# A change to a kernel

A Trainium2 kernel in Tile. Each change is traced through the code before it is run; then its result is given, and at the end why.

## The inputs

The reference program's inputs, by name, type and shape:

~~~text
L0_attn_x: float32 [16, 256, 128]
L0_attn_gamma: float32 [1, 1, 128]
L0_attn_beta: float32 [1, 1, 128]
L0_attn_w_qkv: float32 [128, 384]
L0_attn_w_out: float32 [128, 128]
L0_attn_b_out: float32 [128]
L0_ffn_gate_w: float32 [8, 128]
L0_ffn_w1: float32 [8, 128, 128]
L0_ffn_w2: float32 [8, 128, 128]
L0_ffn_w3: float32 [8, 128, 128]
L0_ffn_sw1: float32 [128, 128]
L0_ffn_sw2: float32 [128, 128]
L0_ffn_sw3: float32 [128, 128]
L0_ffn_expert_bias: float32 [8]
L1_attn_Wq: float32 [128, 1024]
L1_attn_Wk: float32 [128, 1024]
L1_attn_Wv: float32 [128, 1024]
L1_attn_Wo: float32 [1024, 128]
L1_attn_Kq: float32 [16, 64, 64]
L1_attn_Kk: float32 [16, 64, 64]
L1_ffn_Wqkv: float32 [6, 128, 3072]
L1_ffn_q_scale: float32 [6, 64]
L1_ffn_k_scale: float32 [6, 64]
L1_ffn_Wo: float32 [6, 1024, 128]
L1_ffn_ln_g: float32 [6, 128]
L1_ffn_ln_b: float32 [6, 128]
L1_ffn_W1: float32 [6, 128, 682]
L1_ffn_b1: float32 [6, 682]
L1_ffn_W2: float32 [6, 341, 128]
L1_ffn_b2: float32 [6, 128]
~~~

## The kernel

This version passes the check below. Parts that the changes do not touch are left out, as marked.

~~~python
import heapq
from contextlib import ExitStack
from functools import partial
from itertools import zip_longest
import concourse.bass as bass
import concourse.tile as tile
from concourse import mybir
from concourse._compat import with_exitstack
F32 = mybir.dt.float32
I32 = mybir.dt.int32
AF = mybir.ActivationFunctionType
ALU = mybir.AluOpType
AX = mybir.AxisListType
PSUM = bass.MemoryType.PSUM
P = 128
NSEQ = 16
SEQ = 256
TPS = SEQ // P
SPU = 2
NU = NSEQ // SPU
TPU = SPU * TPS
UT = SPU * SEQ
DEPTH = 6
HEADS = 16
DH = 64
WIN = 32
QB = 64
KB = QB + WIN
XW = WIN + SEQ + 1
NB = P // WIN
AHEAD = 3
NEXP = 8
INNER = HEADS * DH
DI = 341
FCH = [(0, 128), (128, 128), (256, 85)]
EPS = 1e-5
FEPS = 1e-12
class Buf:
    def __init__(self, kind):
        self.kind, self.left, self.t, self.slot = kind, 0, None, None
class Step:
    def __init__(self, eng, work, fn, after, takes, uses, rank, table, count):
        self.eng, self.work, self.fn, self.rank = eng, work, fn, rank
        self.count = count
        self.takes, self.uses, self.table = takes, uses, table
        self.next, self.wait = [], 0
        for b in (*takes, *uses):
            b.left += 1
        for s in after:
            s.next.append(self)
            self.wait += 1
class Plan:
    LAG = {"pe": 0.25, "act": 0.15, "dve": 0.12, "pool": 0.15, "sp": 2.0}
    SWITCH = 1.3
    BLOCK, SPAN = 256, 3.6
    def __init__(self, slots):
        self.slots, self.steps, self.tick = slots, [], 0
        self.free = {k: list(range(len(v))) for k, v in slots.items()}
    def step(self, eng, work, fn, after=(), takes=(), uses=(), rank=0, table=None, count=0):
        after = [a for a in after if a is not None]
        s = Step(eng, work, fn, after, takes, uses, rank, table, count)
        self.steps.append(s)
        return s
# ... lines 64 to 79 left out
    def _give(self, b):
        if b.kind != "bank":
            self.free[b.kind].append(b.slot)
            return
        p, h = b.slot
        half = self.free["half"]
        if (p, 1 - h) in half:
            half.remove((p, 1 - h))
            self.free["pair"].append(p)
        else:
            half.append(b.slot)
# ... lines 91 to 177 left out
    def _dense(self, s, now, past, events):
        room = self.BLOCK - s.count
        for t, c in reversed(past):
            room -= c
            if room < 0:
                wait = t + self.SPAN - s.work
                if wait > now + 1e-6:
                    self.unique -= 1
                    heapq.heappush(events, (wait, self.unique, None))
                    return True
                return False
        return False
    def _fits(self, kinds, k):
        want = kinds.count(k)
        if k == "bank":
            return want <= len(self.free["half"]) + 2 * len(self.free["pair"])
        return want <= len(self.free[k])
class Part:
    pass
def interleave(parts):
    for _ in zip_longest(*parts):
        pass
@with_exitstack
def tile_kernel(ctx: ExitStack, tc: tile.TileContext, a: dict, out: bass.AP):
    nc = tc.nc
    pe, act, dve, pool, sp = nc.tensor, nc.scalar, nc.vector, nc.gpsimd, nc.sync
    const = ctx.enter_context(tc.tile_pool(name="const", bufs=1))
    res = ctx.enter_context(tc.tile_pool(name="res", bufs=1))
    small = ctx.enter_context(tc.tile_pool(name="small", bufs=4))
    def load(pl, shape, src, name, **kw):
        t = pl.tile(shape, F32, name=name, tag=name, **kw)
        sp.dma_start(out=t, in_=src)
        return t
    def load_bc(pl, n, src, name, **kw):
        t = pl.tile([P, n], F32, name=name, tag=name, **kw)
        sp.dma_start(out=t, in_=src.partition_broadcast(P))
        return t
    ident = load(const, [P, P], a["c_ident"], "ident")
    nhalf = const.tile([P, 1], F32, name="nhalf")
    pool.memset(nhalf, -0.5)
    ones_mean = const.tile([P, P], F32, name="ones_mean")
    pool.memset(ones_mean, 1.0 / P)
    def bc(ap, shape, axis):
        return ap.unsqueeze(axis).to_broadcast(shape)
    def rsqrt(o, i, n):
        pool.tensor_tensor(o, i, nhalf.to_broadcast([P, n]), ALU.pow)
    def layernorm(dst, src, n):
        st = small.tile([P, n, 6], F32, name="ln_st", tag=f"ln_st{n}")
        mv = small.tile([P, n, 2], F32, name="ln_mv", tag=f"ln_mv{n}")
        ve = small.tile([P, n], F32, name="ln_ve", tag=f"ln_ve{n}")
        rs = small.tile([P, n], F32, name="ln_rs", tag=f"ln_rs{n}")
# ... lines 229 to 233 left out
        for j in range(n):
            dve.tensor_scalar(
                dst[:, j, :], src[:, j, :], mv[:, j, 0:1], rs[:, j : j + 1],
                ALU.subtract, ALU.mult,
            )
    def transpose4(ps, src, n):
        for j in range(n):
            pe.transpose(ps[:, j * P : (j + 1) * P], src[:, j, :], ident)
    def unit_dram(t, u):
        return t[u * SPU : (u + 1) * SPU].rearrange("s (t p) d -> p (s t) d", p=P)
    dr = ctx.enter_context(tc.tile_pool(name="dr", bufs=1, space=bass.MemoryType.DRAM))
    keep = [dr.tile([P, UT], F32, name=f"keep{u}", tag=f"keep{u}") for u in range(NU)]
    xs = [
        res.tile([P, SPU, XW], F32, name=f"xs{u}", tag=f"xs{u}") for u in range(NU)
    ]
    for u in range(NU):
        pool.memset(xs[u][:, :, 0 : WIN + 1], 0.0)
    wp = ctx.enter_context(tc.tile_pool(name="wp", bufs=1))
    def load_attn_weights(wp, i):
        w = {}
        w["qkv"] = wp.tile([P, 2 * INNER], F32, name="d_wqkv", tag="d_wqkv")
        sp.dma_start(out=w["qkv"], in_=a["L1_ffn_Wqkv"][i][:, : 2 * INNER])
        w["vo"] = wp.tile([P, HEADS, P], F32, name="d_wvo", tag="d_wvo")
        w["sc"] = load_bc(wp, 4 * DH, a["qk_scale"][i], "d_sc")
        return w
    def load_ffn_weights(wp, i):
        w = {}
        w["1"] = load(wp, [P, 2 * DI], a["L1_ffn_W1"][i], "d_w1")
        w["2"] = wp.tile([P, 3, P], F32, name="d_w2")
        sp.dma_start(
            out=w["2"][:, 0:2, :],
            in_=a["L1_ffn_W2"][i, 0:256].rearrange("(c p) d -> p c d", p=P),
        )
        sp.dma_start(out=w["2"][:85, 2, :], in_=a["L1_ffn_W2"][i, 256:DI])
        w["b"] = load(wp, [P, 9], a["d_bias"][i], "d_bias")
        return w
    abc = ctx.enter_context(ExitStack())
    xres = abc.enter_context(tc.tile_pool(name="xres", bufs=1))
    xu = [xres.tile([P, TPU, P], F32, name=f"xu{u}", tag=f"xu{u}") for u in range(NU)]
    with ExitStack() as st:
        wa = st.enter_context(tc.tile_pool(name="wa", bufs=1))
        sa = st.enter_context(tc.tile_pool(name="sa", bufs=2))
        pa = st.enter_context(tc.tile_pool(name="pa", bufs=8, space=PSUM))
        def ps():
            return pa.tile([P, 512], F32, name="pa_t", tag="pa")
        xin = []
        def load_x(u):
            t = sa.tile([P, TPU, P], F32, name="xin", bufs=3)
            sp.dma_start(out=t, in_=unit_dram(a["L0_attn_x"], u))
            xin.append(t)
# ... lines 284 to 291 left out
        for u in range(NU):
# ... lines 293 to 295 left out
            xn = sa.tile([P, TPU, P], F32, name="a_xn")
# ... lines 297 to 299 left out
            xnT = sa.tile([P, UT], F32, name="a_xnT")
            act.activation(xnT, pt, AF.Identity, bias=gb[:, 1:2], scale=gb[:, 0:1])
            pk = ps()
            pe.matmul(pk, lhsT=wqkv[:, P : 2 * P], rhs=xnT, start=True, stop=True)
            mk = small.tile([P, SPU], F32, name="a_mk")
# ... lines 305 to 307 left out
            ek = sa.tile([P, UT], F32, name="a_ek")
            sk = small.tile([P, SPU], F32, name="a_sk")
            for s in range(SPU):
                c = slice(s * SEQ, (s + 1) * SEQ)
                act.activation(
                    ek[:, c], pk[:, c], AF.Exp, bias=mk[:, s : s + 1],
                    accum_out=sk[:, s : s + 1],
                )
            rk = small.tile([P, SPU], F32, name="a_rk")
# ... lines 317 to 319 left out
            qT = sa.tile([P, UT], F32, name="a_qT")
# ... lines 321 to 327 left out
            v4 = sa.tile([P, TPU, P], F32, name="a_v4")
# ... lines 329 to 331 left out
            ek4 = sa.tile([P, TPU, P], F32, name="a_ek4")
            act.copy(ek4.rearrange("p j d -> p (j d)"), pe_k)
            pc = ps()
            cx = sa.tile([P, SPU, P], F32, name="a_cx")
# ... lines 336 to 342 left out
            for s in range(SPU):
                dve.scalar_tensor_tensor(
                    cx[:, s, :], pc[:, s * P : (s + 1) * P], rk[:, s : s + 1], bd,
                    ALU.mult, ALU.mult,
                )
            po = ps()
# ... lines 349 to 351 left out
            oT = sa.tile([P, UT], F32, name="a_oT")
# ... lines 353 to 359 left out
            y4 = sa.tile([P, TPU, P], F32, name="a_y4")
            dve.tensor_tensor(
                y4, py.rearrange("p (j d) -> p j d", d=P), bc(bo, [P, TPU, P], 1), ALU.add
            )
            dve.scalar_tensor_tensor(y4, x4, 2.0, y4, ALU.mult, ALU.add)
            layernorm(xu[u], y4, TPU)
    with ExitStack() as st:
        wb = st.enter_context(tc.tile_pool(name="wb", bufs=1))
        sb = st.enter_context(tc.tile_pool(name="sb", bufs=3))
        pb = st.enter_context(tc.tile_pool(name="pb", bufs=8, space=PSUM))
        NE1 = NEXP + 1
        def ps():
            return pb.tile([P, 512], F32, name="pb_t", tag="pb")
# ... lines 373 to 378 left out
        for u in range(NU):
# ... lines 380 to 382 left out
            xt = sb.tile([P, UT], F32, name="b_xT")
# ... lines 384 to 390 left out
            sc = sb.tile([P, TPU, NEXP], F32, name="b_sc")
# ... lines 392 to 394 left out
            bs = sb.tile([P, TPU, NEXP], F32, name="b_bs")
            dve.tensor_tensor(bs, sc, bc(eb, [P, TPU, NEXP], 1), ALU.add)
            sh = [P, TPU, NEXP, NEXP]
            gt = sb.tile(sh, F32, name="b_gt")
            eq = sb.tile(sh, F32, name="b_eq")
            dve.tensor_tensor(gt, bc(bs, sh, 2), bc(bs, sh, 3), ALU.is_gt)
            dve.tensor_tensor(eq, bc(bs, sh, 2), bc(bs, sh, 3), ALU.is_equal)
            eqf = eq.rearrange("p j a b -> p j (a b)")
            dve.tensor_tensor(eqf, eqf, bc(lt, [P, TPU, NEXP * NEXP], 1), ALU.mult)
            dve.tensor_tensor(gt, gt, eq, ALU.add)
            rank = sb.tile([P, TPU, NEXP], F32, name="b_rank")
            dve.tensor_reduce(rank, gt, AX.X, ALU.add)
            s1 = sb.tile([P, TPU, NE1], F32, name="b_s1")
            pool.memset(s1[:, :, NEXP:NE1], 1.0)
            dve.scalar_tensor_tensor(
                s1[:, :, 0:NEXP], rank, 1.5, sc, ALU.is_lt, ALU.mult
            )
            s2 = sb.tile([P, TPU, NE1], F32, name="b_s2")
            dve.tensor_tensor(s2, s1, s1, ALU.mult)
            r4 = sb.tile([P, TPU, P], F32, name="b_r4")
            for j in range(TPU):
                py = ps()
                xj = xt[:, j * P : (j + 1) * P]
                for g in range(3):
# ... lines 419 to 426 left out
                    h = sb.tile([P, 3, P], F32, name="b_h")
                    for k in range(3):
                        e = e0 + k
                        act.activation(
                            h[:, k, :], p1[:, k * P : (k + 1) * P], AF.Silu,
                            scale=s1[:, j, e : e + 1],
                        )
                    for k in range(3):
                        e = e0 + k
                        dve.scalar_tensor_tensor(
                            h[:, k, :], p3[:, k * P : (k + 1) * P], s2[:, j, e : e + 1],
                            h[:, k, :], ALU.mult, ALU.mult,
                        )
                    ph = ps()
                    transpose4(ph, h, 3)
                    hT = sb.tile([P, 3 * P], F32, name="b_hT")
# ... lines 443 to 451 left out
    with ExitStack() as st:
        wc = st.enter_context(tc.tile_pool(name="wc", bufs=1))
        wf = {}
        for nm in ("q", "k"):
            wf[nm] = wc.tile([P, INNER], F32, name=f"c_wf{nm}", tag=f"c_wf{nm}")
        with ExitStack() as pre:
            sp_ = pre.enter_context(tc.tile_pool(name="c_pre", bufs=1))
            pp_ = pre.enter_context(tc.tile_pool(name="c_pps", bufs=2, space=PSUM))
            for nm in ("q", "k"):
                wT = load(sp_, [P, 8, P], a[f"c_w{nm}T"], f"c_w{nm}T")
                kb = sp_.tile([P, 8, P], F32, name=f"c_kb{nm}", tag=f"c_kb{nm}")
                pool.memset(kb, 0.0)
                for h2 in range(2):
                    sl = slice(h2 * DH, (h2 + 1) * DH)
                    sp.dma_start(out=kb[sl, :, sl], in_=a[f"c_K{nm}"][h2])
                for hf in range(2):
                    pw = pp_.tile([P, 512], F32, name="c_pw")
                    for c in range(4):
# ... lines 470 to 472 left out
                        )
                    act.copy(wf[nm][:, hf * 512 : (hf + 1) * 512], pw)
        wv = load(wc, [P, INNER], a["L1_attn_Wv"], "c_wv")
        wo = load(
# ... lines 477 to 479 left out
        sc_ = st.enter_context(tc.tile_pool(name="sc", bufs=2))
        pf_ = st.enter_context(tc.tile_pool(name="pf", bufs=2, space=PSUM))
        pt_ = st.enter_context(tc.tile_pool(name="pt", bufs=2, space=PSUM))
        po_ = st.enter_context(tc.tile_pool(name="po", bufs=1, space=PSUM))
        def ps2():
            return pf_.tile([P, 1024], F32, name="pf_t", tag="pf")
        def ps1():
            return pt_.tile([P, 512], F32, name="pt_t", tag="pt")
        def features(q):
            q.va = sc_.tile([P, TPS, HEADS, DH + 1], F32, name="c_va")
            pool.memset(q.va[:, :, :, DH : DH + 1], 1.0)
            q.fT = {}
            fs = [P, HEADS, DH]
            for t in range(TPS):
                xj = q.xt[:, (q.s * TPS + t) * P : (q.s * TPS + t + 1) * P]
# ... lines 495 to 499 left out
                for nm in ("q", "k"):
                    pf = ps2()
                    for hf in range(2):
                        c = slice(hf * 512, (hf + 1) * 512)
                        pe.matmul(pf[:, c], lhsT=xj, rhs=wf[nm][:, c], start=True, stop=True)
                    f3 = pf.rearrange("p (h f) -> p h f", f=DH)
                    mx = sc_.tile([P, HEADS], F32, name="c_mx")
                    mn = sc_.tile([P, HEADS], F32, name="c_mn")
                    dve.tensor_reduce(mx, f3, AX.X, ALU.max)
                    dve.tensor_reduce(mn, f3, AX.X, ALU.min)
                    e = sc_.tile([P, HEADS, 2, DH], F32, name="c_e")
                    dve.tensor_tensor(e[:, :, 0, :], f3, bc(mx, fs, 2), ALU.subtract)
                    dve.tensor_tensor(e[:, :, 1, :], bc(mn, fs, 2), f3, ALU.subtract)
                    ef = e.rearrange("p h g f -> p (h g f)")
                    act.activation(ef, ef, AF.Exp)
                    sm = sc_.tile([P, 2 * HEADS], F32, name="c_sm")
                    e3 = e.rearrange("p h g f -> p (h g) f")
                    dve.tensor_reduce(sm, e3, AX.X, ALU.add)
                    dve.reciprocal(sm, sm)
                    pool.tensor_tensor(e3, e3, bc(sm, [P, 2 * HEADS, DH], 2), ALU.mult)
                    for g in range(4):
                        if t == 0:
                            q.fT[nm, g] = sc_.tile(
                                [P, 4, SEQ], F32, name=f"c_fT{nm}{g}", tag=f"c_fT{nm}", bufs=8
                            )
                        pz = ps1()
                        for k in range(4):
                            pe.transpose(
                                pz[:, k * P : (k + 1) * P],
                                e[:, 4 * g + k, :, :].rearrange("p g f -> p (g f)"), ident,
                            )
                        dve.tensor_scalar(
                            q.fT[nm, g][:, :, t * P : (t + 1) * P],
                            pz.rearrange("p (h n) -> p h n", n=P), FEPS, None, ALU.max,
                        )
                    yield
        def combine(q):
            y = sc_.tile([P, TPS, HEADS, DH], F32, name="c_y", bufs=1)
            for g in range(4):
                po = po_.tile([P, 2, 512], F32, name="c_po")
                for k in range(4):
                    h = 4 * g + k
                    qf, kf = q.fT["q", g][:, k, :], q.fT["k", g][:, k, :]
                    pA = ps1()
                    pe.matmul(pA[:, 0:SEQ], lhsT=kf[:, 0:P], rhs=qf, start=True, stop=True)
                    pe.matmul(
                        pA[:, SEQ : SEQ + P], lhsT=kf[:, P:SEQ], rhs=qf[:, P:SEQ],
                        start=True, stop=True,
                    )
                    A = sc_.tile([P, 3 * P], F32, name="c_A", bufs=3)
                    dve.tensor_tensor(A, pA[:, : 3 * P], tri, ALU.mult)
                    c = slice(k * (DH + 1), (k + 1) * (DH + 1))
                    pe.matmul(
                        po[:, 0, c], lhsT=A[:, 0:P], rhs=q.va[:, 0, h, :],
                        start=True, stop=True,
                    )
                    pe.matmul(
                        po[:, 1, c], lhsT=A[:, P : 2 * P], rhs=q.va[:, 0, h, :],
                        start=True, stop=False,
                    )
                    pe.matmul(
                        po[:, 1, c], lhsT=A[:, 2 * P : 3 * P], rhs=q.va[:, 1, h, :],
                        start=False, stop=True,
                    )
                o4 = po[:, :, : 4 * (DH + 1)].rearrange("p t (k d) -> p t k d", d=DH + 1)
                z = sc_.tile([P, TPS, 4], F32, name="c_z")
                dve.tensor_scalar(z, o4[:, :, :, DH], FEPS, None, ALU.add)
                dve.reciprocal(z, z)
                dve.tensor_tensor(
                    y[:, :, 4 * g : 4 * g + 4, :], o4[:, :, :, 0:DH],
                    bc(z, [P, TPS, 4, DH], 3), ALU.mult,
                )
                yield
            for t in range(TPS):
                j = q.s * TPS + t
                yT = sc_.tile([P, 8, P], F32, name="c_yT")
                yt = y[:, t, :, :].rearrange("p h d -> p (h d)")
                for hf in range(2):
                    pz = ps1()
                    for k in range(4):
                        c = 4 * hf + k
                        pe.transpose(
                            pz[:, k * P : (k + 1) * P], yt[:, c * P : (c + 1) * P], ident
                        )
                    act.copy(yT[:, 4 * hf : 4 * hf + 4, :].rearrange("p c n -> p (c n)"), pz)
                pr = ps1()
                for c in range(8):
                    pe.matmul(
                        pr[:, :P], lhsT=yT[:, c, :], rhs=wo[:, c, :],
                        start=(c == 0), stop=(c == 7),
                    )
                dve.tensor_tensor(q.r4[:, j, :], pr[:, :P], xu[q.u][:, j, :], ALU.add)
            if q.s == SPU - 1:
                layernorm(xu[q.u], q.r4, TPU)
                px = ps1()
                transpose4(px, xu[q.u], TPU)
                for h2 in range(2):
                    hp = slice(h2 * DH, (h2 + 1) * DH)
                    act.copy(
                        xs[q.u][hp, :, WIN + h2 : WIN + h2 + SEQ],
                        px[hp, :].rearrange("p (s n) -> p s n", s=SPU),
                    )
                sp.dma_start(out=keep[q.u], in_=xu[q.u].rearrange("p j d -> p (j d)"))
            yield
        before = None
        for u in range(NU):
            px = ps1()
            transpose4(px, xu[u], TPU)
            xt = sc_.tile([P, UT], F32, name="c_xT")
            act.copy(xt, px)
            r4 = sc_.tile([P, TPU, P], F32, name="c_r4")
            for s in range(SPU):
                q = Part()
                q.u, q.s, q.xt, q.r4 = u, s, xt, r4
                interleave([features(q)] if before is None else [combine(before), features(q)])
                before = q
        interleave([combine(before)])
    abc.close()
    with ExitStack() as st:
        wps = [wp, st.enter_context(tc.tile_pool(name="wp2", bufs=1))]
        wps = [wp, st.enter_context(tc.tile_pool(name="wp2", bufs=1))]
        cd = st.enter_context(tc.tile_pool(name="cd", bufs=1))
        sd = st.enter_context(tc.tile_pool(name="sd", bufs=3))
        pp = st.enter_context(tc.tile_pool(name="pp", bufs=1, space=PSUM))
        def several(pl, n, shape, name):
            return [pl.tile(shape, F32, name=f"{name}{k}", tag=f"{name}{k}") for k in range(n)]
        win = cd.tile([P, TPS, 2 * WIN], F32, name="d_win")
        for b in range(NB):
            r = slice(b * WIN, (b + 1) * WIN)
            o = (b % 2) * WIN
            sp.dma_start(out=win[r], in_=a["c_win"][r, :, o : o + 2 * WIN])
        rope = load(cd, [P, 2, TPS, 2 * DH], a["c_rope"], "d_rope")
        hs = [P, HEADS, DH]
        slots = {
            "pair": several(pp, 4, [P, 1024], "pp"),
            "kT": several(cd, 2, [P, 8, WIN + SEQ], "d_kT"),
            "qT": several(cd, 3, [P, 8, P], "d_qT"),
            "xw": several(cd, 2, [P, TPS * NB, P], "d_xw"),
            "sq": several(cd, 2, hs, "d_sq"),
            "t1": several(cd, 4, hs, "d_t1"),
            "t2": several(cd, 2, hs, "d_t2"),
            "e": several(cd, 2, [P, 8, 2, 2 * WIN], "d_e"),
            "eT": several(cd, 2, [P, 8, P], "d_eT"),
            "zT": several(cd, 2, [P, SEQ // QB, HEADS, QB], "d_zT"),
            "wj": several(cd, 1, [P, 3, 512], "d_wj"),
            "xc": several(cd, 1, [P, TPU, P], "f_xc"),
            "xn": several(cd, 1, [P, UT], "f_xn"),
            "h": several(cd, 4, [P, UT], "f_h"),
        }
        for kT in slots["kT"]:
            pool.memset(kT[:, :, 0:WIN], 0.0)
        plan = Plan(slots)
        step = plan.step
        def heads(ap):
            return ap.rearrange("p (h d) -> p h d", d=DH)
        def swapped(ap):
            return ap.rearrange("p (h x d) -> p h x d", x=2, d=DH // 2)[:, :, ::-1, :]
        def inv_norm(x, n):
            dve.tensor_scalar(x, x, 1e-24, None, ALU.max)
            y = sd.tile([P, n], F32, name="d_ny")
            t = sd.tile([P, n], F32, name="d_nt")
            dve.tensor_scalar(
                y.bitcast(I32), x.bitcast(I32), -0.5, 1597463007.0, ALU.mult, ALU.add
            )
            for _ in range(3):
                dve.tensor_tensor(t, y, y, ALU.mult)
                dve.scalar_tensor_tensor(t, t, -0.5, x, ALU.mult, ALU.mult)
                dve.scalar_tensor_tensor(y, t, 1.5, y, ALU.add, ALU.mult)
            return y
        def projections(q, t):
            rank = q.rank + t
            xj = q.x[:, WIN + t * P : WIN + (t + 1) * P]
            o = Part()
            t1s, adds, reds = [], [], []
            def product(qk, pj):
                for hf in range(2):
                    c = qk * INNER + hf * 512
                    pe.matmul(
                        pj.t[:, hf * 512 : (hf + 1) * 512], lhsT=xj,
                        rhs=q.w["qkv"][:, c : c + 512], start=True, stop=True,
                    )
            def first(qk, pj, t1):
                cc = slice(qk * DH, (qk + 1) * DH)
                dve.tensor_tensor(
                    t1.t, heads(pj.t), bc(q.lay.tab[:, 0, t, cc], hs, 1), ALU.mult
                )
            def second(qk, pj, t2):
                cc = slice(qk * DH, (qk + 1) * DH)
                h4 = [P, HEADS, 2, DH // 2]
                dve.tensor_tensor(
                    t2.t.rearrange("p h (x d) -> p h x d", x=2), swapped(pj.t),
                    bc(q.lay.tab[:, 1, t, cc].rearrange("p (x d) -> p x d", x=2), h4, 1),
                    ALU.mult,
                )
            def squares(qk, sq):
                if qk == 0:
                    o.ss = sd.tile([P, 2, HEADS], F32, name="d_ss")
                dve.tensor_reduce(o.ss[:, qk, :], sq.t, AX.X, ALU.add)
            def norms():
                o.rn = inv_norm(o.ss.rearrange("p g h -> p (g h)"), 2 * HEADS)
            def scale(qk, t1):
                pool.tensor_tensor(
                    t1.t, t1.t, bc(o.rn[:, qk * HEADS : (qk + 1) * HEADS], hs, 2), ALU.mult
                )
            def turn(t1, pz):
                for c in range(8):
                    pe.transpose(
                        pz.t[:, c * P : (c + 1) * P],
                        t1.t[:, 2 * c : 2 * c + 2, :].rearrange("p h d -> p (h d)"), ident,
                    )
            def put(dst, off, pz):
                act.copy(
                    dst.t[:, :, off : off + P], pz.t.rearrange("p (c n) -> p c n", n=P)
                )
            for qk in range(2):
                pj, sq, t1, t2 = Buf("pair"), Buf("sq"), Buf("t1"), Buf("t2")
                mm = step(
                    "pe", 1.76, partial(product, qk, pj), [*q.ready, *q.loaded, q.gate(t)],
                    [pj, t1], rank=rank, count=8,
                )
                s = step(
                    "act", 0.97,
                    lambda sq=sq, pj=pj: act.activation(sq.t, heads(pj.t), AF.Square),
                    [mm], [sq], [pj], rank,
                )
                a1 = step("dve", 1.14, partial(first, qk, pj, t1), [mm, q.tabbed], [], [pj, t1], rank)
                a2 = step("dve", 1.14, partial(second, qk, pj, t2), [mm, q.tabbed], [t2], [pj], rank)
                reds.append(step("dve", 1.14, partial(squares, qk, sq), [s, *reds], [], [sq], rank))
                adds.append(
                    step(
                        "pool", 2.35,
                        lambda t1=t1, t2=t2: pool.tensor_tensor(t1.t, t1.t, t2.t, ALU.add),
                        [a1, a2], [], [t1, t2], rank,
                    )
                )
                t1s.append(t1)
            nm = step("dve", 2.5, norms, reds, rank=rank)
            if t == 0:
                q.kT = Buf("kT")
            qT = Buf("qT")
            o.done = []
            for qk in range(2):
                dst, off = (q.kT, WIN + t * P) if qk else (qT, 0)
                pz = Buf("pair")
                m = step("pool", 1.9, partial(scale, qk, t1s[qk]), [nm, adds[qk]], [], [t1s[qk]], rank)
                tn = step("pe", 0.88, partial(turn, t1s[qk], pz), [m], [pz], [t1s[qk]], rank, count=16)
                new = [dst] if (qk == 0 or t == 0) else []
                o.done.append(
                    step(
                        "act", 0.97, partial(put, dst, off, pz), [tn], new,
                        [pz] + ([] if new else [dst]), rank,
                    )
                )
            q.turned.append(o.done[1])
            o.qT = qT
            q.tiles.append(o)
        def windows(q):
            pz, rank = Buf("pair"), q.rank
            def spread():
                x = q.x
                src = bass.AP(x.tensor, x.offset, [x.ap[0], [WIN, TPS * NB], [0, 2], [1, 2 * WIN]])
                act.copy(
                    xd.t.rearrange("p h d -> p (h d)").rearrange(
                        "p (b a k) -> p b a k", a=2, k=2 * WIN
                    ),
                    src,
                )
            def turn():
                for b in range(TPS * NB):
                    pe.transpose(
                        pz.t[:, b * P : (b + 1) * P],
                        xd.t.rearrange("p h d -> p (h d)")[:, b * P : (b + 1) * P], ident,
                    )
            xd, q.xw = Buf("sq"), Buf("xw")
            begun = every[q.n - 1].soft[0] if q.n else None
            dp = step("act", 0.97, spread, [*q.ready, begun], [xd, q.xw, pz], [], rank)
            tn = step("pe", 0.88, turn, [dp], [], [xd, pz], rank, count=16)
            q.spread = step(
                "act", 0.97,
                lambda: act.copy(q.xw.t.rearrange("p b d -> p (b d)"), pz.t), [tn], [], [pz, q.xw], rank,
            )
        def attention(q, t):
            rank = q.rank + t
            o = q.tiles[t]
            qT, kT = o.qT, q.kT
            pS, e, eT = Buf("pair"), Buf("e"), Buf("eT")
            def scores(g):
                for c in (2 * g, 2 * g + 1):
                    for par in range(2):
                        r = slice(par * DH, (par + 1) * DH)
                        s0 = par * 512 + c * 2 * WIN
                        for b in range(NB):
                            k0 = t * P + b * WIN
                            pe.matmul(
                                pS.t[b * WIN : (b + 1) * WIN, s0 : s0 + 2 * WIN],
                                lhsT=qT.t[r, c, b * WIN : (b + 1) * WIN],
                                rhs=kT.t[r, c, k0 : k0 + 2 * WIN],
                                start=True, stop=True,
                            )
            def mask():
                dve.tensor_tensor(
                    e.t.rearrange("p c a k -> p a c k"),
                    pS.t.rearrange("p (a c k) -> p a c k", a=2, k=2 * WIN),
                    win[:, t, :].unsqueeze(1).unsqueeze(1).to_broadcast([P, 2, 8, 2 * WIN]),
                    ALU.add,
                )
            def each():
                return e.t.rearrange("p c a k -> p (c a) k")
            es = [P, HEADS, 2 * WIN]
            def top():
                o.m = sd.tile([P, HEADS], F32, name="d_m")
                dve.tensor_reduce(o.m, each(), AX.X, ALU.max)
            def below():
                pool.tensor_tensor(each(), each(), bc(o.m, es, 2), ALU.subtract)
            def exps():
                ef = e.t.rearrange("p c a k -> p (c a k)")
                act.activation(ef, ef, AF.Exp)
            def total():
                o.z = sd.tile([P, HEADS], F32, name="d_z")
                dve.tensor_reduce(o.z, each(), AX.X, ALU.add)
                dve.reciprocal(o.z, o.z)
            def divide():
                pool.tensor_tensor(each(), each(), bc(o.z, es, 2), ALU.mult)
            def turn(pz):
                for c in range(8):
                    pe.transpose(
                        pz.t[:, c * P : (c + 1) * P],
                        e.t[:, c, :, :].rearrange("p a k -> p (a k)"), ident,
                    )
            def mix(g, pz):
                for j in range(2):
                    b = 2 * g + j
                    for par in range(2):
                        r = slice(par * DH, (par + 1) * DH)
                        pe.matmul(
                            pz.t[:, par * 512 : (par + 1) * 512].rearrange(
                                "p (c n) -> p c n", n=QB
                            )[:, :, j * WIN : (j + 1) * WIN],
                            lhsT=q.xw.t[r, t * NB + b, :],
                            rhs=eT.t[r, :, b * WIN : (b + 1) * WIN], start=True, stop=True,
                        )
            def put(g, pz):
                act.copy(q.zT.t[:, 2 * t + g, :, :].rearrange("p h n -> p (h n)"), pz.t)
            sc = []
            for g in range(4):
                sc.append(
                    step(
                        "pe", 0.48, partial(scores, g), [o.done[0], *q.turned[: t + 1], *sc[-1:]],
                        [] if g else [pS], [qT, kT] + ([pS] if g else []), rank, count=64,
                    )
                )
            mk = step("dve", 1.15, mask, sc, [e], [pS], rank)
            tp = step("dve", 1.15, top, [mk], [], [e], rank)
            be = step("pool", 1.95, below, [tp], [], [e], rank)
            ex = step("act", 1.0, exps, [be], [], [e], rank, ("exp", 0))
            q.soft.append(tp)
            sm = step("dve", 1.35, total, [ex], [], [e], rank)
            dv = step("pool", 1.95, divide, [sm], [], [e], rank)
            pz = Buf("pair")
            te = step("pe", 0.88, partial(turn, pz), [dv], [pz], [e], rank, count=16)
            pe_ = step(
                "act", 0.97,
                lambda: act.copy(eT.t.rearrange("p c n -> p (c n)"), pz.t), [te], [eT], [pz], rank,
            )
            if t == 0:
                q.zT = Buf("zT")
            for g in range(2):
                pz2 = Buf("pair")
                new = [q.zT] if t == 0 and g == 0 else []
                mx = step(
                    "pe", 0.95, partial(mix, g, pz2), [pe_, q.spread, *q.mixed[:1]], [pz2, *new],
                    [eT, q.xw] + ([] if new else [q.zT]), rank, count=16,
                )
                q.mixed.append(mx)
                q.outs.append(
                    step("act", 0.97, partial(put, g, pz2), [mx], [], [pz2, q.zT], rank)
                )
        def output(q):
            pr = Buf("bank")
            def product():
                for h in range(HEADS):
                    pe.matmul(
                        pr.t[:, :SEQ], lhsT=q.w["vo"][:, h, :], rhs=q.zT.t[:, :, h, :],
                        start=(h == 0), stop=(h == HEADS - 1),
                    )
            def add():
                for h2 in range(2):
                    hp = slice(h2 * DH, (h2 + 1) * DH)
                    xo = q.x[hp, WIN + h2 : WIN + h2 + SEQ]
                    dve.tensor_tensor(xo, pr.t[hp, :SEQ], xo, ALU.add)
            rank = q.rank + 1
            mm = step("pe", 6.9, product, [*q.outs, *q.lay.joined], [pr], [q.zT], rank, count=64)
            return step("dve", 0.9, add, [mm], [], [pr], rank)
        def join(i, lay, after, rank):
            wv = a["L1_ffn_Wqkv"][i][:, 2 * INNER :]
            wo = a["L1_ffn_Wo"][i].rearrange("(c p) d -> p c d", p=P)
            def fetch(g, b):
                sp.dma_start(out=b.t[:, 0, :], in_=wv[:, g * 512 : (g + 1) * 512])
                sp.dma_start(
                    out=b.t[:, 1, :].rearrange("p (c d) -> p c d", d=P),
                    in_=wo[:, 4 * g : 4 * g + 4, :],
                )
            def turn(b, pz):
                for c in range(4):
                    pe.transpose(
                        pz.t[:, c * P : (c + 1) * P], b.t[:, 0, c * P : (c + 1) * P], ident
                    )
            def product(b, pz):
                for c in range(4):
                    for par in range(2):
                        r = slice(par * DH, (par + 1) * DH)
                        h = 4 * par + c
                        pe.matmul(
                            pz.t[:, h * P : (h + 1) * P], lhsT=b.t[r, 2, c * P : (c + 1) * P],
                            rhs=b.t[r, 1, c * P : (c + 1) * P], start=True, stop=True,
                        )
            def put(g, pz):
                act.copy(
                    lay.w["vo"].rearrange("p (a c) d -> p a c d", a=2)[:, :, 4 * g : 4 * g + 4, :],
                    pz.t.rearrange("p (a c d) -> p a c d", a=2, d=P),
                )
            for g in range(2):
                b, pz, pt = Buf("wj"), Buf("pair"), Buf("bank")
                ld = step("sp", 2.0, partial(fetch, g, b), after, [b], [], rank)
                tn = step("pe", 0.45, partial(turn, b, pt), [ld], [pt], [b], rank, count=8)
                cp = step(
                    "act", 0.55, lambda b=b, pt=pt: act.copy(b.t[:, 2, :], pt.t), [tn], [], [b, pt], rank
                )
                pm = step("pe", 1.0, partial(product, b, pz), [cp], [pz], [b], rank, count=32)
                lay.joined.append(step("act", 0.97, partial(put, g, pz), [pm], [], [pz], rank))
        def feed_forward(u, w, after, loaded, rank):
            x = xs[u]
            px, pn, po = Buf("bank"), Buf("bank"), Buf("bank")
            xc, xn = Buf("xc"), Buf("xn")
            gates, firsts, hs_ = [], [], []
            o = Part()
            def turn():
                for s in range(SPU):
                    for t in range(TPS):
                        j = s * TPS + t
                        pe.transpose(
                            px.t[:, j * P : (j + 1) * P],
                            x[:, s, WIN + t * P : WIN + (t + 1) * P], ident,
                        )
            def stats():
                o.mv = sd.tile([P, TPU, 2], F32, name="f_mv")
                stt = sd.tile([P, TPU, 6], F32, name="f_st")
                o.ve = sd.tile([P, TPU], F32, name="f_ve")
                for j in range(TPU):
                    dve.bn_stats(stt[:, j, :], px.t[:, j * P : (j + 1) * P])
                for j in range(TPU):
                    dve.bn_aggr(o.mv[:, j, :], stt[:, j, :])
                dve.tensor_scalar(o.ve, o.mv[:, :, 1], EPS, None, ALU.add)
            def root():
                o.rs = sd.tile([P, TPU], F32, name="f_rs")
                rsqrt(o.rs, o.ve, TPU)
            def centre():
                for j in range(TPU):
                    dve.tensor_scalar(
                        xc.t[:, j, :], px.t[:, j * P : (j + 1) * P], o.mv[:, j, 0:1],
                        o.rs[:, j : j + 1], ALU.subtract, ALU.mult,
                    )
            def affine():
                act.activation(
                    xn.t, pn.t, AF.Identity, bias=w["b"][:, 7:8], scale=w["b"][:, 6:7]
                )
            def inner(g, c, pj):
                c0, n = FCH[c]
                pe.matmul(
                    pj.t[:n, :], lhsT=w["1"][:, g * DI + c0 : g * DI + c0 + n], rhs=xn.t,
                    start=True, stop=True,
                )
            def gelu(c, pj, h):
                n = FCH[c][1]
                act.activation(
                    h.t[:n, :], pj.t[:n, :], AF.Gelu, bias=w["b"][:n, 3 + c : 4 + c]
                )
            def gated(c, pj, h):
                n = FCH[c][1]
                dve.scalar_tensor_tensor(
                    h.t[:n, :], pj.t[:n, :], w["b"][:n, c : c + 1], h.t[:n, :],
                    ALU.add, ALU.mult,
                )
            def outer(hb):
                for c, (_, n) in enumerate(FCH):
                    pe.matmul(
                        po.t, lhsT=w["2"][:n, c, :], rhs=hb[c].t[:n, :],
                        start=(c == 0), stop=(c == 2),
                    )
            def add():
                for h2 in range(2):
                    hp = slice(h2 * DH, (h2 + 1) * DH)
                    xo = x[hp, :, WIN + h2 : WIN + h2 + SEQ]
                    dve.scalar_tensor_tensor(
                        xo, po.t[hp, :].rearrange("p (s n) -> p s n", s=SPU),
                        w["b"][hp, 8:9], xo, ALU.add, ALU.add,
                    )
            tn = step("pe", 0.45, turn, after, [px], [], rank)
            sx = step("dve", 1.7, stats, [tn], [], [px], rank)
            rt = step("pool", 1.1, root, [sx], rank=rank)
            cn = step("dve", 1.3, centre, [rt], [xc], [px], rank)
            tb = step("pe", 0.45, lambda: transpose4(pn.t, xc.t, TPU), [cn], [pn], [xc], rank)
            af = step("act", 0.7, affine, [tb, *loaded], [xn], [pn], rank)
            hb = [Buf("h") for _ in FCH]
            for c in range(len(FCH)):
                pg = Buf("bank")
                gm = step("pe", 0.86, partial(inner, 1, c, pg), [af], [pg], [xn], rank)
                gates.append(
                    step(
                        "act", 0.62, partial(gelu, c, pg, hb[c]), [gm], [hb[c]], [pg], rank,
                        ("gelu", len(FCH), rank),
                    )
                )
            for c in range(len(FCH)):
                pa = Buf("bank")
                am = step("pe", 0.86, partial(inner, 0, c, pa), [af, gates[c]], [pa], [xn], rank)
                firsts.append(
                    step("dve", 0.68, partial(gated, c, pa, hb[c]), [am, gates[c]], [], [pa, hb[c]], rank)
                )
            ou = step("pe", 2.58, partial(outer, hb), firsts, [po], hb, rank)
            return step("dve", 1.4, add, [ou], [], [po], rank)
        def make_tables(q, w):
            tab = cd.tile([P, 2, TPS, 2 * DH], F32, name="d_tab", bufs=2)
            for k in range(2):
                dve.tensor_tensor(
                    tab[:, k, :, :], rope[:, k, :, :],
                    bc(w["sc"][:, k * 2 * DH : (k + 1) * 2 * DH], [P, TPS, 2 * DH], 1),
                    ALU.mult,
                )
            q.tab = tab
        class Seq(Part):
            def gate(self, t):
                k = 2 * self.n + t - AHEAD
                return every[k // 2].soft[k % 2] if k >= 0 else None
        every, ffn, last = [], [[None] * NU for _ in range(DEPTH)], {}
        for i in range(DEPTH):
            lay = Part()
            def fetch_a(i=i, lay=lay):
                lay.w.update(load_attn_weights(wps[i % 2], i))
            def fetch_f(i=i, lay=lay):
                lay.wff.update(load_ffn_weights(wps[i % 2], i))
# ... lines 1041 to 1045 left out
            lf = step("sp", 4.0, fetch_f, [last.get(("f", i - 2))], rank=base)
            lb = step("dve", 0.8, partial(make_tables, lay, lay.w), [la], rank=base)
            join(i, lay, [la, begun], early)
            for u in range(NU):
                adds = []
                for s in range(SPU):
                    q = Seq()
# ... lines 1053 to 1064 left out
                    for t in range(TPS):
                        attention(q, t)
                    adds.append(output(q))
                ffn[i][u] = feed_forward(u, lay.wff, adds, [lf], q.rank + 3.5)
            last["a", i] = adds[-1]
            last["f", i] = ffn[i][NU - 1]
        with tc.manual_schedule():
            plan.run()
        def half(kind, u, h):
            b = slots[kind][u % 2]
            b = b.rearrange("p c a d -> p (c a d)") if len(b.shape) == 4 else b.rearrange("p h d -> p (h d)")
            return b[:, h * UT : (h + 1) * UT]
# ... lines 1077 to 1094 left out
def _constants(np):
# ... lines 1096 to 1105 left out
    first = band & ((np.arange(P)[:, None] >= QB) | (k >= WIN))
    win = np.where(np.stack([first, band], axis=1), 0.0, -3.0e38)
    c["c_win"] = np.tile(win[:, :, None, :], (1, 1, 4, 1)).reshape(P, TPS, 4 * KB)
    f = np.float32
# ... lines 1110 to 1115 left out
    power = ((t - SEQ // 2) / f(WIN // 2)).astype(np.float64)
    scale = base[None, :] ** power[:, None]
    scale = np.concatenate([scale, scale], -1)
    sign = np.where(np.arange(DH) < DH // 2, -1.0, 1.0)[None, :]
    qk = 8.0
    tab = np.stack(
        [
            np.stack([np.cos(freqs) * scale * qk, np.cos(freqs) / scale], axis=1),
            np.stack([np.sin(freqs) * sign * scale * qk, np.sin(freqs) * sign / scale], axis=1),
        ]
    )
# ... lines 1127 to 1129 left out
_PLAIN = [
# ... lines 1131 to 1154 left out
def kernel(**inputs):
# ... lines 1156 to 1160 left out
    args = {
        n: nc.dram_tensor(n, v.shape, mybir.dt.from_np(v.dtype), kind="ExternalInput").ap()
        for n, v in arrays.items()
    }
    out = nc.dram_tensor("out_0", (NSEQ, SEQ, P), F32, kind="ExternalOutput").ap()
# ... lines 1166 to 1170 left out
~~~

## The check

Each version is built for the chip and then run in the instruction-level simulator with its race detector on. The run must end, and the outputs must be finite and agree with the reference within bounds. A version can fail by a data race, a semaphore race, a deadlock, NaN or inf, wrong values, a read of memory that it has not written, or a refusal by the build. The simulator fills memory that was never written with NaN and refuses most reads of bytes that still belong to an earlier tile. Tile gives a tile its slot at its first write; tiles of one tag take their slots in the order in which the code first writes them, while other ready work may be reordered; a deadlock over slots is found when the kernel is built.

## Change 1, to the kernel above

~~~diff
--- before.py
+++ after.py
@@ -733,7 +733,7 @@
                     )
                 )
                 t1s.append(t1)
-            nm = step("dve", 2.5, norms, reds, rank=rank)
+            nm = o.normed = step("dve", 2.5, norms, reds, rank=rank)
             if t == 0:
                 q.kT = Buf("kT")
             qT = Buf("qT")
@@ -741,7 +741,9 @@
             for qk in range(2):
                 dst, off = (q.kT, WIN + t * P) if qk else (qT, 0)
                 pz = Buf("pair")
-                m = step("pool", 1.9, partial(scale, qk, t1s[qk]), [nm, adds[qk]], [], [t1s[qk]], rank)
+                m = adds[0]
+                if qk:
+                    m = step("pool", 1.9, partial(scale, qk, t1s[qk]), [nm, adds[qk]], [], [t1s[qk]], rank)
                 tn = step("pe", 0.88, partial(turn, t1s[qk], pz), [m], [pz], [t1s[qk]], rank, count=16)
                 new = [dst] if (qk == 0 or t == 0) else []
                 o.done.append(
@@ -810,10 +812,15 @@
                 o.m = sd.tile([P, HEADS], F32, name="d_m")
                 dve.tensor_reduce(o.m, each(), AX.X, ALU.max)
             def below():
-                pool.tensor_tensor(each(), each(), bc(o.m, es, 2), ALU.subtract)
+                dve.scalar_tensor_tensor(
+                    o.m, o.m, -1.0, o.rn[:, 0:HEADS], ALU.mult, ALU.mult
+                )
             def exps():
-                ef = e.t.rearrange("p c a k -> p (c a k)")
-                act.activation(ef, ef, AF.Exp)
+                for h in range(HEADS):
+                    act.activation(
+                        each()[:, h, :], each()[:, h, :], AF.Exp,
+                        bias=o.m[:, h : h + 1], scale=o.rn[:, h : h + 1],
+                    )
             def total():
                 o.z = sd.tile([P, HEADS], F32, name="d_z")
                 dve.tensor_reduce(o.z, each(), AX.X, ALU.add)
@@ -850,8 +857,8 @@
                 )
             mk = step("dve", 1.15, mask, sc, [e], [pS], rank)
             tp = step("dve", 1.15, top, [mk], [], [e], rank)
-            be = step("pool", 1.95, below, [tp], [], [e], rank)
-            ex = step("act", 1.0, exps, [be], [], [e], rank, ("exp", 0))
+            be = step("dve", 0.25, below, [tp, o.normed], rank=rank)
+            ex = step("act", 3.4, exps, [be], [], [e], rank, ("exp", 0))
             q.soft.append(tp)
             sm = step("dve", 1.35, total, [ex], [], [e], rank)
             dv = step("pool", 1.95, divide, [sm], [], [e], rank)
~~~

### Trace

1. The diff, hunk by hunk.
 - Hunk 1 names the norm step `o.normed`.
 - Hunk 2 drops the pool `scale` for qk=0. `t1s[0]` is turned right after `adds[0]`, so qT holds unnormalised q.
 - Hunk 3, `below`: the pool subtraction over `e` becomes a vector op on `o.m` [128,16], in place, reading `o.rn[:, 0:16]`. `exps` becomes 16 activations of [128,64], with `bias=o.m[:, h:h+1]` and `scale=o.rn[:, h:h+1]`.
 - Hunk 4: `be` moves to the vector engine, waits `[tp, o.normed]`, and lists no Buf. `ex` is estimated at 3.4.
 - The tags whose lifetimes grow are `d_ny` (the tile behind `o.rn`) and `d_m`, both in `sd` with `bufs=3`. No shape grows.

2. Does the algebra hold? Before, the exponent was (rn·q)·k + mask − max. Now raw scores s = q·k are masked, m = max(s + mask), and the activation gives exp(rn·(s+mask) − rn·m). `below` computes (m·−1)·rn through `ALU.mult, ALU.mult`. The ScalarE page of the Trainium skill states `func(scale * in + bias)`, one fused multiply-add with a single rounding. rn comes from an inverse square root of a value clamped at 1e-24, so it is positive and keeps the maximum where it is. The formula matches.

3. Do head indices agree? `turn` in `projections` takes `t1.t[:, 2 * c : 2 * c + 2, :]`, so chunk c holds heads 2c and 2c+1, at partitions 0–63 and 64–127. `scores` puts par at `par * 512 + c * 2 * WIN`. For c=0: columns 0 and 512. For c=3: 192 and 704. For c=7: 448 and 960. `mask` stores into `e` as (c, a, k), and `each()` merges (c a), so index h = 2c+par: 0,1; 6,7; 14,15. `o.ss[:, 0, :]` reduces `heads(pj.t)` in the same order, so `o.rn[:, h]` belongs to head h. `o.rn[:, 16:32]` still goes to k through `qk * HEADS` at qk=1.

4. Do partitions agree? `pS.t[b * WIN : (b + 1) * WIN, ...]` takes queries b·32 to b·32+31 of tile t: 0–31, 32–63, and last 96–127. `o` in `attention` is `q.tiles[t]`, and its rn has one row per token of the same tile. A per-partition scale is therefore the query's own scale. Closed by `o = q.tiles[t]`.

5. Can the mask make NaN? Masked entries are about −3.0e38. A scale below about 1.13 keeps the product finite. Above that it becomes −inf inside the activation; the finite bias cannot turn that into NaN, and the ScalarE page gives −Inf→0 for exp. The stored value is 0 either way. A row whose entries are all masked would still have its own maximum subtracted, and the band in `_constants` is partly left out; the change adds no such row. The largest entry gives exp of a rounding residue near 0, so the sum stays near or above 1.

6. Are operands legal? Scale and bias are [128,1] fp32 SBUF slices, which the ScalarE page allows as per-partition pointers. The vector op reads two SBUF tensors, both starting at partition 0, so the two-quadrant hang does not arise. `activation` in place on one slice reads and writes the same addresses. Each slice is 64 fp32 of `e`, and h = 15 ends at 1024, the tile's width.

7. Who writes `o.rn` before its first read? `norms` sets it, and `be` waits on `o.normed`. Python names resolve when steps run, so `below` sees the attribute. `q.normed` is not needed: `o` is the same Part. `ex` waits on `be`, and `be` on `tp`, which creates `o.m`.

8. Does removing the q scale lose an order? `tn` for qk=0 waits on `adds[0]`, the last writer of t1 (after `a1` and `a2`), and uses that t1 Buf. The sum of squares reads `sq`, not t1. `scores` waits on `o.done[0]` and on `q.turned`, whose k put still follows `nm`. No reader of qT expects the scaled value elsewhere. Without listing `e`, `be` leaves `e` counted by `ex`, `sm`, `dv` and `te`, so the buffer is not given back early.

9. Is `d_m` still safe with three slots? `o.m` now lives until `exps` instead of `below`. `e` has two slots, given back after `te`, which follows `exps`. With tiles j and j+1 holding `e`, `mask` of j+2 must wait for `te` of one of them. So at most two `o.m` are awaiting exps when another `top` comes, and three slots suffice.

10. Is `d_ny` safe with three slots? This is the main suspicion. `o.rn` of tile j formerly died at the `scale` steps; now it lives to `exps(j)`. `norms(j+3)` is the fourth first write. The gate reads `k = 2 * self.n + t - AHEAD`, so the product of tile j+3 waits on `soft[...]`, which is `tp(j)`: before `be(j)` and `ex(j)`, not after. The gate alone does not put `exps(j)` before `norms(j+3)`.

11. Follow the planned times, T being the end of `tp(j)`. `be(j)` is ready near T+0.12 and takes 0.25, so `ex(j)` is ready near T+0.5. For tile j+3, two products of 1.76 on one tensor queue end no earlier than T+3.5; then a square of 0.97 and a reduction of 1.14 follow, and norms start about T+6. `exps(j)` is thus ready some 5 µs before `norms(j+3)` and has a lower rank (`rank = q.rank + t`). A gelu stretch on the scalar engine could still delay it, since `("gelu", len(FCH), rank)` groups three of 0.62 and a switch costs 1.3, while `Square` carries no table. The picking in `run` is left out, so the emitted order there is not settled.

12. If `norms(j+3)` came first, would that be a cycle? Its vector write would wait for `exps(j)` on the scalar queue. `exps(j)` needs `be(j)`, ready about 6 µs earlier on the vector queue, so probably ahead. The scalar steps that depend on `norms(j+3)` begin with the k put, after norms 2.5, pool `scale` 1.9 and `turn` 0.88, another 5 µs later. A cycle needs `exps(j)` queued behind that put or behind another scalar step that waits, directly or through a queue, for those norms, or `be(j)` behind those norms. A stall is likelier than a cycle, unless the builder requires the old tile's last access to be emitted first under `tc.manual_schedule()`; the printed lines do not settle that.

13. Weighing. Index order, sign, mask and operand rules close. The riskiest new access is the read of `o.rn` by `exps`, whose three slots are only bounded by the gate at `tp(j)` and about 5 µs of planned slack; `be` at `[tp, o.normed]` closes the data order, not the slot bound. If it fails, a build-time slot deadlock is met first. The forecast is a pass, with that deadlock as the remaining risk.

Verdict before the run: it passes the check (chance of passing: 69 in 100).

### Result

The version produced NaN or inf.

~~~text
NonfiniteError: dt.float32@d_e0_9574_set+576:[[1024, 128], [1, 64]]_scaled_and_biased has 63 nonfinite elements, 0.76904296875%
~~~

## Trying a fix

Step 5 saw the overflow but called it harmless; the check rejects it. `d_e0` plus 576 elements is head 576/64 = 9, a [128, 64] slice, and 63 of 8192 is 0.769%. "scaled_and_biased" is the activation argument. `mask` leaves about -3.0e38; the new `scale=o.rn[:, h : h + 1]` multiplies it, passing fp32's 3.40e38 once rn exceeds 1.134. The 63 are likely one query's masked keys. Before the change `o.rn` scaled q ahead of the mask. The repair must keep mask times rn finite: `inv_norm` clamps at 1e-24, so rn reaches about 1e12 and -1.0e26 gives -1e38. The constant in `_constants` feeds every `win` slice, so it covers all heads and tiles without another operation.

~~~diff
--- before.py
+++ after.py
@@ -1112,5 +1112,5 @@
     band = (k >= r) & (k <= r + WIN)
     first = band & ((np.arange(P)[:, None] >= QB) | (k >= WIN))
-    win = np.where(np.stack([first, band], axis=1), 0.0, -3.0e38)
+    win = np.where(np.stack([first, band], axis=1), 0.0, -1.0e26)
     c["c_win"] = np.tile(win[:, :, None, :], (1, 1, 4, 1)).reshape(P, TPS, 4 * KB)
     f = np.float32
~~~

With rn at most about 1e12 the scaled mask stays near -1e38 or smaller in magnitude, so it is finite. For any ordinary query norm it is still far below where exp reaches zero, and real scores cannot approach 1e26. No tile, step or slot changes, and the failing version had already built and reached these activations. A race or value fault later in the run is the remaining risk, a small one, so a pass is likely. Chance of passing: 91 in 100.

The patched version passed the check.

The pass confirms that shrinking the mask constant removes the nonfinite activation arguments, and that no race or wrong value hid behind them; the patched version was not run on a chip. It gives up no part of the change. By the ScalarE page the unpatched exp also gives 0 for these entries, so the patch quiets the check and does not mend a result that a chip would get wrong. That the 63 elements are one query's masked keys is inferred. The lines that define `r` and `k` are left out; if they are the query's index within its block of `QB` and the key's column, the printed `band` and `first` leave query 0 of the first tile one key out of 64 and mask the other 63.

## Why change 1 failed

The deciding rule is the check's own ban on inf, met inside the instruction. The ScalarE page says -Inf after the affine gives 0 for exp (measured), so by that page only the checker objects. In the original kernel `scale` multiplied q before `scores`; the mask was never multiplied, and `below` only subtracted a maximum.

The trace in hindsight. Step 5 reached the line and the number: "Above that it becomes −inf inside the activation", followed by "The stored value is 0 either way". Both sentences agree with the ScalarE page; the error is that the step took them to close the matter, assuming without checking that only stored results count. The check lists "NaN or inf" as a failure beside its demand that outputs be finite.

What remained was to ask whether rn exceeds the threshold. `squares` reduces the square of the raw projection `pj`, and nothing printed keeps its inverse norm below 1.13.

Step 13 repeated the error by saying the mask rules close, and moved the risk to the slots of `d_ny`. The patched version keeps the same `bufs=3` and the same read of `o.rn` in `exps`, and it passes, so the deadlock feared in steps 10 to 12 did not occur there. Step 13's "If it fails, a build-time slot deadlock is met first" was false too: the failing version was built and ran as far as `exps`. Step 2's "The formula matches" passed over one term: the mask, added unscaled before, is now multiplied by rn.

To carry over. When a per-row scale moves from before a mask to after it, multiply the mask constant by the largest scale that can occur, for which the clamp gives a bound, and compare with the fp32 maximum. An inf in an activation's scaled and biased argument fails this check even where the function maps it to 0.
